# A change to a kernel

A Trainium2 kernel in raw Bass. Each change is traced through the code before it is run; then its result is given, and at the end why.

## The inputs

From the reference program:

~~~python
kernel_name = 'mk_conv_seq_d2_conv_nchw16_r2_356d16'
_drawn_inputs = setup_inputs
def setup_inputs(seed: int=0):
    np.random.seed(seed)
    _w = jnp.asarray
    def _rec_inputs():
        import jax
        import jax.numpy as jnp
        _gk = jax.random.key(seed)
        x = -7.109e-05 + 0.9999 * jax.random.normal(jax.random.fold_in(_gk, 1), (1, 16, 1024, 1024), jnp.float32)
        return x
    x = _rec_inputs()
    def _L0_conv_setup():
        import jax, jax.numpy as jnp
        import numpy as np
        EPS = 1e-06
        key = jax.random.key(seed)
        k0, k1, k2 = jax.random.split(key, 3)
        B, H, S, MW = (1, 16, 1024, 32)
        x = jax.random.normal(k0, (B, H, S, S), dtype=jnp.float32)
        W1 = jax.random.normal(k1, (1, MW), dtype=jnp.float32)
        b1 = jnp.zeros((MW,), dtype=jnp.float32)
        W2 = jax.random.normal(k2, (MW, H), dtype=jnp.float32) * (1.0 / np.sqrt(MW))
        b2 = jnp.zeros((H,), dtype=jnp.float32)
        c = jnp.float32(0.1)
        L_multiplier = jnp.float32(1.0)
        init_L = jnp.float32(512.0)
        return {'x': x, 'W1': W1, 'b1': b1, 'W2': W2, 'b2': b2, 'c': c, 'L_multiplier': L_multiplier, 'init_L': init_L}
    _L0_conv_all = _L0_conv_setup()
    _L0_conv_in = {k: v for k, v in _L0_conv_all.items() if k in ('W1', 'b1', 'W2', 'b2', 'c', 'L_multiplier', 'init_L')}
    del _L0_conv_all
    def _L1_conv_setup():
        import jax, jax.numpy as jnp
        import numpy as np
        B, N, T, S = (1, 16, 1024, 1024)
        G, I = (1, 2)
        M = N // G
        key = jax.random.key(seed)
        ks = jax.random.split(key, 8)
        return {'inputs': jax.random.normal(ks[0], (B, N, T, S), dtype=jnp.float32), 'qw1': jax.random.normal(ks[1], (B, T, G, I, M), dtype=jnp.float32) * 0.05, 'qw2': jax.random.normal(ks[2], (B, T, G, I, M), dtype=jnp.float32) * 0.05, 'kw1': jax.random.normal(ks[3], (B, S, G, I, M), dtype=jnp.float32) * 0.05, 'kw2': jax.random.normal(ks[4], (B, S, G, I, M), dtype=jnp.float32) * 0.05, 'qdd': jax.random.normal(ks[5], (B, T, G, M), dtype=jnp.float32) * 0.05, 'kdd': jax.random.normal(ks[6], (B, S, G, M), dtype=jnp.float32) * 0.05, 'w': jax.random.normal(ks[7], (G, M, M), dtype=jnp.float32) * 0.02}
    _L1_conv_all = _L1_conv_setup()
    _L1_conv_in = {k: v for k, v in _L1_conv_all.items() if k in ('qw1', 'qw2', 'kw1', 'kw2', 'qdd', 'kdd', 'w')}
    del _L1_conv_all
    return {'x': x, 'L0_conv_W1': _L0_conv_in['W1'], 'L0_conv_b1': _L0_conv_in['b1'], 'L0_conv_W2': _L0_conv_in['W2'], 'L0_conv_b2': _L0_conv_in['b2'], 'L0_conv_c': _L0_conv_in['c'], 'L0_conv_L_multiplier': _L0_conv_in['L_multiplier'], 'L0_conv_init_L': _L0_conv_in['init_L'], 'L1_conv_qw1': _L1_conv_in['qw1'], 'L1_conv_qw2': _L1_conv_in['qw2'], 'L1_conv_kw1': _L1_conv_in['kw1'], 'L1_conv_kw2': _L1_conv_in['kw2'], 'L1_conv_qdd': _L1_conv_in['qdd'], 'L1_conv_kdd': _L1_conv_in['kdd'], 'L1_conv_w': _L1_conv_in['w']}
def setup_inputs(seed=0):
    import zlib
    import numpy as np
    out = dict(_drawn_inputs(seed))
    spreads = {'L0_conv_b1': (0.0, 0.1), 'L0_conv_b2': (0.0, 0.1)}
    factors = {'L1_conv_qw1': 4.033, 'L1_conv_qw2': 4.011, 'L1_conv_kw1': 3.98, 'L1_conv_kw2': 3.996}
    for name, (base, spread) in spreads.items():
        noise = np.random.default_rng([zlib.crc32(name.encode()), seed]).standard_normal(out[name].shape)
        drawn = base * np.exp(spread * noise) if base else spread * noise
        out[name] = jnp.asarray(drawn.astype(out[name].dtype))
    for name, factor in factors.items():
        out[name] = (out[name] * factor).astype(out[name].dtype)
    return out
~~~

## The kernel

This version passes the check below. Lines that stand in the diff are not repeated here, as marked.

~~~python
import concourse.bass as bass
from concourse import mybir
F32 = mybir.dt.float32
ALU = mybir.AluOpType
ACT = mybir.ActivationFunctionType
P = 128
H = 16
S = 1024
W = 128
BLOCKS = S // W
REGIONS = S // W
HALF = REGIONS // 2
GS = 2
GROUPS = BLOCKS // GS
GP = H * GS
HID = 32
SLOTS = P // HID
ROWS = 8
TILES = W // ROWS
COLS = ROWS * W
BANK = 512
# ... lines 22 to 37 stand in the diff
    a_mats = nc.dram_tensor("a_mats", (REGIONS, CHUNKS, H, H, CHUNK), F32, kind="Internal").ap()
    b_mats = nc.dram_tensor("b_mats", (BLOCKS, H, H, W), F32, kind="Internal").ap()
    from contextlib import ExitStack
    with ExitStack() as ctx:
        def sb(name, shape):
            return ctx.enter_context(nc.sbuf_tensor(name, shape, F32))
        def sem(name):
            return ctx.enter_context(nc.semaphore(name))
        y = sb("y", [P, W // 2, W, 2])
        x_stage = sb("x_stage", [P, XSLOTS, XROWS, W])
        mixed = sb("mixed", [P, W, W])
        mats_b = sb("mats_b", [P, GS * H * W])
        mats_a = [sb(f"mats_a{i}", [P, GS * H * CHUNK]) for i in range(2)]
        hidden = sb("hidden", [P, RING, COLS])
        log_table = sb("log_table", [P, TABLE])
        row_scale = sb("row_scale", [P, S])
        w2_blocks = sb("w2_blocks", [P, 2, P])
        w2_rows = sb("w2_rows", [P, H])
        ident = sb("ident", [P, P])
        a_inputs = sb("a_inputs", [P, 896])
        w1_col = sb("w1_col", [P, 1])
        b1_col = sb("b1_col", [P, 1])
        b2_col = sb("b2_col", [P, 2])
        relu_b1 = sb("relu_b1", [P, 1])
        zero_col = sb("zero_col", [P, 1])
        slot_col = sb("slot_col", [P, 1])
        c_col = sb("c_col", [P, 1])
        thr_col = sb("thr_col", [P, 3])
        spare_b = mixed[:].rearrange("p t s -> p (t s)")
        spare_a = hidden[:].rearrange("p r c -> p (r c)")
        comp = {"a": spare_a[:, 0:2048], "b": spare_b[:, 0:2048]}
        term = {"a": spare_a[:, 2048:4096], "b": spare_b[:, 2048:4096]}
        turned = {"a": spare_a[:, 2048:4096], "b": spare_b[:, 4096:6144]}
        first = {"a": a_inputs[:, 0:256], "b": spare_b[:, 6144:6400]}
        second = {"a": a_inputs[:, 256:512], "b": spare_b[:, 6400:6656]}
        diag = {"a": a_inputs[:, 512:640], "b": spare_b[:, 6656:6784]}
        w_eye = a_inputs[:, 640:896]
        main = ctx.enter_context(nc.psum_tensor("main", [P, 2, COLS], F32))
        bias = ctx.enter_context(nc.psum_tensor("bias", [P, 2, COLS], F32))
        weights_in = {"a": sem("weights_in_a"), "b": sem("weights_in_b")}
        consts_in = sem("consts_in")
        w2_in = sem("w2_in")
        w1_in = sem("w1_in")
        b2_in = sem("b2_in")
        zeroed = sem("zeroed")
        mats_zeroed = sem("mats_zeroed")
        indices_made = sem("indices_made")
        ident_made = sem("ident_made")
        dve_step = sem("dve_step")
        w2_placed = sem("w2_placed")
        logs_wanted = sem("logs_wanted")
        logs_made = sem("logs_made")
        tables_made = sem("tables_made")
        comp_made = sem("comp_made")
        a_transposed = sem("a_transposed")
        a_turned = sem("a_turned")
        mats_out = {"a": sem("mats_out_a"), "b": sem("mats_out_b")}
        relu_b1_made = sem("relu_b1_made")
        table_loaded = sem("table_loaded")
        const_bias_made = sem("const_bias_made")
        const_bias_read = sem("const_bias_read")
        x_in = [sem(f"x_in{i}") for i in range(XSLOTS)]
        a_in = [sem(f"a_in{i}") for i in range(2)]
        b_in = sem("b_in")
        nd_ready = sem("nd_ready")
        hidden_ready = sem("hidden_ready")
        hidden_used = sem("hidden_used")
        y_ready = sem("y_ready")
        y_const_ready = sem("y_const_ready")
        main_ready = sem("main_ready")
        main_taken = sem("main_taken")
# ... lines 109 to 155 stand in the diff
        @block.sync
        def _(sp):
            def load_compact(part, v1, v2, vd):
                for dst, src in ((first[part], v1), (second[part], v2)):
                    sp.dma_start(dst.rearrange("p (b i) -> p b i", b=BLOCKS),
                                 src.rearrange("o (b p) g i m -> p (o b) (g i m)", p=P)).then_inc(weights_in[part], DMA)
                sp.dma_start(diag[part].rearrange("p (b m) -> p b m", b=BLOCKS),
                             vd.rearrange("o (b p) g m -> p (o b) (g m)", p=P)).then_inc(weights_in[part], DMA)
# ... lines 164 to 170 stand in the diff
                t0 = k * W + i * XROWS
                for b in range(BLOCKS):
                    sp.dma_start(of_block(x_stage, XSLOTS * XROWS * W, b, slot * XROWS * W, [[1, XROWS * W]]),
                                 x[0, :, t0:t0 + XROWS, b * W:(b + 1) * W]).then_inc(x_in[slot], DMA)
            def load_mats_a(q):
                if q >= 2:
                    sp.wait_ge(main_ready, a_tiles_through(q - 2))
                for b in range(BLOCKS):
                    sp.dma_start(of_block(mats_a[q % 2], GS * H * CHUNK, b, b % GS * CHUNK, [[GS * CHUNK, H], [1, CHUNK]]),
                                 a_mats[q // CHUNKS, q % CHUNKS]).then_inc(a_in[q % 2], DMA)
            def load_mats_b():
                for b in range(BLOCKS):
                    sp.dma_start(of_block(mats_b, GS * H * W, b, b % GS * W, [[GS * W, H], [1, W]]),
                                 b_mats[b]).then_inc(b_in, DMA)
            def save_mats(part):
                for half in range(2):
                    sp.wait_ge(main_taken if part == "b" else a_turned, half + 1)
                    src = turned[part][:, half * COLS:(half + 1) * COLS]
                    m = slice(half * (H // 2), (half + 1) * (H // 2))
                    if part == "b":
                        dst = b_mats[:, m].rearrange("b m n j -> (m n) b j")
                        src = src.rearrange("p (b j) -> p b j", b=BLOCKS)
                    else:
                        dst = a_mats[:, :, m].rearrange("k c m n e -> (m n) (k c) e")
                        src = src.rearrange("p (kc e) -> p kc e", e=CHUNK)
                    sp.dma_start(dst, src).then_inc(mats_out[part], DMA)
            sp.dma_start(c_col[:], c.partition_broadcast(P)).then_inc(consts_in, DMA)
            sp.dma_start(thr_col[:, 0:1], L_mult.partition_broadcast(P)).then_inc(consts_in, DMA)
            sp.dma_start(thr_col[:, 1:2], init_L.partition_broadcast(P)).then_inc(consts_in, DMA)
            for col, vector in ((w1_col, W1), (b1_col, b1)):
                sp.dma_start(col[:, 0:1], bass.AP(vector.tensor, vector.offset, [[0, SLOTS], [1, HID], [1, 1]]))\
                    .then_inc(w1_in, DMA)
            sp.dma_start(w2_rows[:], bass.AP(W2.tensor, W2.offset, [[0, SLOTS], [H, HID], [1, H]])).then_inc(w2_in, DMA)
            for g in range(GROUPS):
                sp.dma_start(b2_col[GP * g:GP * (g + 1), 0:1],
                             bass.AP(b2.tensor, b2.offset, [[1, H], [0, GS], [1, 1]])).then_inc(b2_in, DMA)
            load_compact("b", kw1, kw2, kdd)
            load_x(0)
            load_x(1)
            load_compact("a", qw1, qw2, qdd)
            sp.dma_start(w_eye, w.rearrange("g m n -> g (m n)").partition_broadcast(P)).then_inc(weights_in["a"], DMA)
            for q in range(2, XSLOTS):
                load_x(q)
            save_mats("b")
            sp.wait_ge(mats_out["b"], 2 * DMA)
            sp.wait_ge(mats_zeroed, 3)
            load_mats_b()
            for q in range(XSLOTS, XCHUNKS + XSLOTS):
                load_x(q)
            save_mats("a")
            sp.wait_ge(mats_out["a"], 2 * DMA)
# ... lines 222 to 242 stand in the diff
                           allow_small_or_imprecise_dtypes=True).then_inc(indices_made, 1)
            pool.wait_ge(indices_made, 1)
            for q in range(SLOTS):
                nc.gpsimd.iota(slot_col[HID * q:HID * (q + 1), :], pattern=[[1, 1]], base=W * q,
                               channel_multiplier=0, allow_small_or_imprecise_dtypes=True).then_inc(indices_made, 1)
            pool.wait_ge(indices_made, SLOTS + 1)
            nc.gpsimd.memset(ident[:], 0.0).then_inc(ident_made, 1)
            pool.wait_ge(ident_made, 1)
            nc.gpsimd.affine_select(out=ident[:], in_=ident[:], compare_op=ALU.not_equal, fill=1.0, base=0,
                                    pattern=[[-1, P]], channel_multiplier=1).then_inc(ident_made, 1)
            pool.wait_ge(ident_made, 2)
            for i in range(2):
                nc.gpsimd.memset(mats_a[i][:], 0.0).then_inc(mats_zeroed, 1)
            pool.wait_ge(tables_made, 1)
            pool.wait_ge(logs_made, 2)
            for k in range(REGIONS):
# ... lines 259 to 272 stand in the diff
                            hidden_tile(h).rearrange("p (j s) -> p j s", j=ROWS),
                            bass.AP(logs.tensor, logs.offset, [list(logs.ap[0]), [1, ROWS], [1, W]]),
                            bass.AP(scales.tensor, scales.offset, [list(scales.ap[0]), [1, ROWS], [0, W]]),
                            ALU.mult).then_inc(nd_ready, 1)
        @block.scalar
        def _(act):
            act.wait_ge(zeroed, 1)
            nc.scalar.activation(relu_b1[:], zero_col[:], ACT.Ln, bias=1.0).then_inc(table_loaded, 1)
            act.wait_ge(logs_wanted, 1)
            nc.scalar.activation(row_scale[:, 0:W], row_scale[:, 0:W], ACT.Ln, bias=1.0, scale=c_col[:, 0:1])\
                .then_inc(logs_made, 1)
            act.wait_ge(logs_wanted, 2)
            nc.scalar.activation(log_table[:], log_table[:], ACT.Ln, bias=1.0, scale=c_col[:, 0:1]).then_inc(logs_made, 1)
            nc.scalar.activation(row_scale[:, W:], row_scale[:, W:], ACT.Ln, bias=1.0, scale=c_col[:, 0:1])\
                .then_inc(logs_made, 1)
            act.wait_ge(w1_in, 2 * DMA)
            act.wait_ge(table_loaded, 1)
# ... lines 290 to 317 stand in the diff
                    if k == 0:
# ... lines 319 to 346 stand in the diff
            def step(instruction):
                steps[0] += 1
                instruction.then_inc(dve_step, 1)
                dve.wait_ge(dve_step, steps[0])
            def absolute(ap):
                return dve.scalar_tensor_tensor(out=ap, in0=ap, scalar=-1.0, in1=ap, op0=ALU.mult, op1=ALU.max)
            dve.memset(zero_col[:], 0.0).then_inc(zeroed, 1)
            dve.memset(w2_blocks[:], 0.0).then_inc(zeroed, 1)
            dve.wait_ge(consts_in, 3 * DMA)
            step(absolute(c_col[:]))
            step(dve.tensor_tensor(thr_col[:, 2:3], thr_col[:, 0:1], thr_col[:, 1:2], ALU.mult))
            step(absolute(thr_col[:, 2:3]))
            dve.wait_ge(indices_made, SLOTS + 1)
            dve.tensor_scalar(row_scale[:, 0:W], log_table[:, W - 1:2 * W - 1], thr_col[:, 2:3], None, ALU.max)\
               .then_inc(logs_wanted, 1)
            step(dve.tensor_scalar(row_scale[:, W:], log_table[:, 2 * W - 1:], thr_col[:, 2:3], None, ALU.max))
            dve.tensor_scalar(log_table[:], log_table[:], slot_col[:, 0:1], 0.0, ALU.subtract, ALU.max)\
               .then_inc(logs_wanted, 1)
            dve.wait_ge(w2_in, DMA)
            dve.wait_ge(zeroed, 2)
            for q in range(SLOTS):
                at = q // GS * GP + q % GS
                rows_q = w2_rows[HID * q:HID * (q + 1), :]
                dve.tensor_copy(bass.AP(w2_blocks, HID * q * 2 * P + at, [[2 * P, HID], [P + P // 2, 2], [GS, H]]),
                                rows_q.unsqueeze(1).to_broadcast([HID, 2, H])).then_inc(w2_placed, 1)
            def square(ap):
                return ap.rearrange("p (b m n) -> p b m n", b=BLOCKS, m=H)
            def rank_one(part, i, dst):
                shape = [P, BLOCKS, H, H]
                u = first[part].rearrange("p (b i m) -> p b i m", b=BLOCKS, i=2)[:, :, i, :]
                v = second[part].rearrange("p (b i m) -> p b i m", b=BLOCKS, i=2)[:, :, i, :]
                return dve.tensor_tensor(square(dst), u.unsqueeze(3).to_broadcast(shape),
                                         v.unsqueeze(2).to_broadcast(shape), ALU.mult)
            def diagonal(ap, blocks):
                return bass.AP(ap.tensor, ap.offset, [list(ap.ap[0]), [H * H, blocks], [H + 1, H]])
            def compact(part):
                dve.wait_ge(weights_in[part], DMA * (3 + (part == "a")))
                if part == "a":
                    eye = diagonal(w_eye, 1)
                    step(dve.tensor_scalar(eye, eye, 1.0, None, ALU.add))
                rank_one(part, 0, comp[part])
                step(rank_one(part, 1, term[part]))
                step(dve.tensor_tensor(comp[part], comp[part], term[part], ALU.add))
                if part == "a":
                    whole = comp[part].rearrange("p (b f) -> p b f", b=BLOCKS)
                    step(dve.tensor_tensor(whole, whole, w_eye.unsqueeze(1).to_broadcast([P, BLOCKS, H * H]), ALU.add))
                on = diagonal(comp[part], BLOCKS)
                dve.tensor_tensor(on, on, diag[part].rearrange("p (b m) -> p b m", b=BLOCKS), ALU.add)\
                   .then_inc(comp_made, 1)
            def invert(part):
                step(dve.tensor_scalar(row_scale[:, part], row_scale[:, part], EPS, None, ALU.add))
                step(dve.reciprocal(row_scale[:, part], row_scale[:, part]))
                dve.tensor_scalar(row_scale[:, part], row_scale[:, part], w1_col[:, 0:1], None, ALU.mult)\
                   .then_inc(tables_made, 1)
            dve.wait_ge(logs_made, 1)
            dve.wait_ge(w1_in, 2 * DMA)
            invert(slice(0, W))
            dve.wait_ge(b2_in, GROUPS * DMA)
            step(dve.tensor_copy(b2_col[:, 1:2], b2_col[:, 0:1]))
            dve.wait_ge(const_bias_made, 1)
            dve.tensor_tensor(b2_col[P // 2:, 1:2], b2_col[P // 2:, 0:1], bias[P // 2:, 1, 0:1], ALU.add)\
               .then_inc(const_bias_read, 1)
            dve.wait_ge(const_bias_read, 1)
            compact("b")
            def finish_tile(k, T):
# ... lines 412 to 449 stand in the diff
            compact("a")
            for half in range(2):
# ... lines 452 to 462 stand in the diff
                pe.wait_ge(comp_made, 1 + (part == "a"))
                for half in range(2):
                    for b in range(BLOCKS):
                        at = (2 * b + half) * P
                        mm = pe.transpose(psum[:, half, b * P:(b + 1) * P], comp[part][:, at:at + P], ident[:])
                    mm.then_inc(ready, 1)
            pe.wait_ge(ident_made, 2)
            pe.wait_ge(w2_placed, SLOTS)
            pe.wait_ge(relu_b1_made, 1)
            for g in range(2):
                mm = pe.matmul(bias[:, 1, 0:1], w2_blocks[:, g, :], relu_b1[:, 0:1], start=(g == 0), stop=(g == 1))
            mm.then_inc(const_bias_made, 1)
            pe.wait_ge(const_bias_read, 1)
            def of_group(g):
# ... lines 477 to 524 stand in the diff
                    pe.wait_ge(y_const_ready, (k + 1) * XCHUNKS)
                if k == 0:
                    pe.wait_ge(b_in, PER_LOAD)
                for C in range(TILES):
# ... lines 529 to 539 stand in the diff
def kernel(**inputs):
    import numpy as np
    import concourse.bacc as bacc
    from concourse.bass_utils import run_bass_kernel_spmd
    nc = bacc.Bacc("TRN2", target_bir_lowering=False, num_devices=1, dynamic_dma_scratch_size=SMALL_SCRATCH)
    arrays, args = {}, []
    for name in _INS:
        a = np.ascontiguousarray(inputs[name])
        if a.ndim < 2 and a.size == 1:
            a = a.reshape(1, 1)
        arrays[f"in_{name}"] = a
        args.append(nc.dram_tensor(f"in_{name}", a.shape, mybir.dt.from_np(a.dtype), kind="ExternalInput").ap())
    result = nc.dram_tensor("out_mixed", (1, H, S, S), F32, kind="ExternalOutput").ap()
    build(nc, *args, result)
    r = run_bass_kernel_spmd(nc, [arrays], core_ids=[0])
    return r.results[0]["out_mixed"]
~~~

## The check

Each version is built for the chip and then run in the instruction-level simulator with its race detector on. The run must end, and the outputs must be finite and agree with the reference within bounds. A version can fail by a data race, a semaphore race, a deadlock, NaN or inf, wrong values, a read of memory that it has not written, or a refusal by the build. The simulator fills memory that was never written with NaN and refuses most reads of bytes that still belong to an earlier tile.

## Change 1, to the kernel above

~~~diff
--- before.py
+++ after.py
@@ -22,16 +22,17 @@
 CHUNK = 32
 CHUNKS = W // CHUNK
 TPC = CHUNK // ROWS
-XROWS = 16
-XTILES = XROWS // ROWS
+SET = CHUNK // 2
+XROWS = SET
 XCHUNKS = W // XROWS
 XSLOTS = 5
-LAG = 6
+LAG = 4
 RING = 4
 SETUP_TILES = 2
 TABLE = S + W - 1
 DMA = 16
 PER_LOAD = BLOCKS * DMA
+PER_STORE = 2 * BLOCKS * DMA
 EPS = 1e-6
 SMALL_SCRATCH = 1024
 def build(nc, x, W1, b1, W2, b2, c, L_mult, init_L, qw1, qw2, kw1, kw2, qdd, kdd, w, out):
@@ -109,47 +110,55 @@
         out_done = [sem(f"out_done{i}") for i in range(CHUNKS)]
         def groups_of(k):
             return 1 if k < HALF else 2
-        def hidden_index(k, T, g):
+        def bias_row(n):
+            return n // TPC * CHUNK + (n % 2) * SET + (n % TPC // 2) * ROWS
+        def hidden_index(k, n, g):
             before = sum(TILES * groups_of(r) for r in range(k))
-            return before + T * groups_of(k) + g
-        def row_by_row(k, T, g):
-            return groups_of(k) == 2 and g == 1 and T % 4 == 3
-        def nd_count(k, T, g):
-            return 1 + sum(not row_by_row(r, U, f) for r in range(k + 1) for U in range(TILES)
-                           for f in range(groups_of(r)) if (r, U, f) < (k, T, g))
+            return before + n * groups_of(k) + g
         def hidden_tile(index):
             return hidden[:, index % RING, :]
         def b_tile(k, C):
             return SETUP_TILES + k * (2 * TILES) + C
         def a_tile(k, T):
             return SETUP_TILES + k * (2 * TILES) + TILES + T
-        def bias_index(k, T):
-            return k * TILES + T
+        def bias_index(k, n):
+            return k * TILES + n
         def chunk_index(k, cc):
             return k * CHUNKS + cc
         def a_tiles_through(q):
             return a_tile(q // CHUNKS, (q % CHUNKS) * TPC + TPC - 1) + 1
-        def x_index(k, T):
-            return k * XCHUNKS + T // XTILES
-        def x_landed(k, T):
-            q = x_index(k, T)
+        def x_index(k, row):
+            return k * XCHUNKS + row // XROWS
+        def x_landed(k, row):
+            q = x_index(k, row)
             return x_in[q % XSLOTS], (q // XSLOTS + 1) * PER_LOAD
+        def bias_done(q):
+            k, i = q // XCHUNKS, q % XCHUNKS
+            return bias_index(k, i // 2 * TPC + 2 + i % 2) + 1
         low_half, high_half = slice(0, P // 2), slice(P // 2, P)
+        def place(t):
+            h, a, r, e = t // 64, t // 32 % 2, t // 16 % 2, t % 16
+            return 32 * r + 16 * a + e, h
         def y_rows(into, first_row, n):
-            return y[into, first_row % (W // 2):first_row % (W // 2) + n, :, first_row // (W // 2)]
-        def x_rows(of, k, T, top, n):
-            at = T % XTILES * ROWS + top
-            return x_stage[of, x_index(k, T) % XSLOTS, at:at + n, :]
+            i, h = place(first_row)
+            return y[into, i:i + n, :, h]
+        def x_rows(of, k, first_row, n):
+            at = first_row % XROWS
+            return x_stage[of, x_index(k, first_row) % XSLOTS, at:at + n, :]
         def mixed_place(t):
-            return 2 * (t % (W // 2)) + t // (W // 2)
+            i, h = place(t)
+            return 2 * i + h
         def mixed_rows(first_row, n):
             return bass.AP(mixed, mixed_place(first_row) * W, [[W * W, P], [2 * W, n], [1, W]])
+        def tile_row(T, r):
+            return T // TPC * CHUNK + r * SET + T % TPC * (ROWS // 2)
         def of_block(tensor, pitch, b, offset, dims):
             start = (b // GS) * GP + b % GS
             return bass.AP(tensor, start * pitch + offset, [[GS * pitch, H]] + dims)
-        def store_block(eng, k, cc, b):
-            return eng.dma_start(out[0, :, k * W + cc * CHUNK:k * W + (cc + 1) * CHUNK, b * W:(b + 1) * W],
-                                 of_block(mixed, W * W, b, mixed_place(cc * CHUNK) * W, [[2 * W, CHUNK], [1, W]]))
+        def store_set(eng, k, cc, b, r):
+            first_row = cc * CHUNK + r * SET
+            return eng.dma_start(out[0, :, k * W + first_row:k * W + first_row + SET, b * W:(b + 1) * W],
+                                 of_block(mixed, W * W, b ^ (GS * r), mixed_place(first_row) * W, [[2 * W, SET], [1, W]]))
         def phase_steps():
             return [(s if s < TILES else None, s - LAG if s >= LAG else None) for s in range(TILES + LAG)]
         block = ctx.enter_context(nc.Block())
@@ -164,7 +173,7 @@
             def load_x(q):
                 k, i = q // XCHUNKS, q % XCHUNKS
                 if q >= XSLOTS:
-                    sp.wait_ge(y_ready, (q - XSLOTS + 1) * XTILES)
+                    sp.wait_ge(y_ready, bias_done(q - XSLOTS))
                     if (q - XSLOTS) // XCHUNKS < HALF:
                         sp.wait_ge(y_const_ready, q - XSLOTS + 1)
                 slot = q % XSLOTS
@@ -222,21 +231,17 @@
             load_mats_a(0)
             load_mats_a(1)
             for k in range(REGIONS):
-                for s, (T, U) in enumerate(phase_steps()):
+                for T, n in phase_steps():
                     if T is not None and T % TPC == TPC - 1:
                         q = chunk_index(k, T // TPC) + 2
                         if q < REGIONS * CHUNKS:
                             load_mats_a(q)
-                    if T is not None and T % TPC == TPC - 1:
-                        sp.wait_ge(main_taken, a_tile(k, T) + 1)
-                        for b in range(BLOCKS):
-                            store_block(sp, k, T // TPC, b).then_inc(out_done[T // TPC], DMA)
-                    if U is not None and U % XTILES == XTILES - 1:
-                        q = x_index(k + 1, U) + XSLOTS
+                    if n is not None and n % TPC >= 2:
+                        q = x_index(k + 1, bias_row(n)) + XSLOTS
                         if q < REGIONS * XCHUNKS:
                             load_x(q)
             for cc in range(CHUNKS):
-                sp.wait_ge(out_done[cc], REGIONS * PER_LOAD)
+                sp.wait_ge(out_done[cc], REGIONS * PER_STORE)
         @block.gpsimd
         def _(pool):
             nc.gpsimd.iota(log_table[:], pattern=[[1, TABLE]], base=-(W - 1), channel_multiplier=0,
@@ -259,14 +264,12 @@
                 if k == 1:
                     pool.wait_ge(tables_made, 2)
                     pool.wait_ge(mats_out["a"], 2 * DMA)
-                for T in range(TILES):
+                for n in range(TILES):
                     for g in range(groups_of(k)):
-                        if row_by_row(k, T, g):
-                            continue
-                        h = hidden_index(k, T, g)
+                        h = hidden_index(k, n, g)
                         if h >= RING:
                             pool.wait_ge(hidden_used, h - RING + 1)
-                        t0 = k * W + T * ROWS
+                        t0 = k * W + bias_row(n)
                         logs = log_table[:, t0 - SLOTS * W * g:t0 - SLOTS * W * g + ROWS]
                         scales = row_scale[:, t0:t0 + ROWS]
                         nc.gpsimd.tensor_tensor(
@@ -290,28 +293,18 @@
             nc.scalar.activation(relu_b1[:], b1_col[:], ACT.Relu).then_inc(relu_b1_made, 1)
             nc.scalar.activation(mats_b[:], zero_col[:].to_broadcast([P, GS * H * W]), ACT.Copy)\
                 .then_inc(mats_zeroed, 1)
-            def make_hidden(k, T):
+            def make_hidden(k, n):
                 for g in range(groups_of(k)):
-                    h = hidden_index(k, T, g)
-                    if row_by_row(k, T, g):
-                        act.wait_ge(hidden_used, h - RING + 1)
-                        t0 = k * W + T * ROWS
-                        for j in range(ROWS):
-                            at = t0 - SLOTS * W * g + j
-                            one = nc.scalar.activation(hidden_tile(h)[:, j * W:(j + 1) * W], log_table[:, at:at + W],
-                                                       ACT.Relu, bias=b1_col[:, 0:1], scale=row_scale[:, t0 + j:t0 + j + 1])
-                        one.then_inc(hidden_ready, 1)
-                    else:
-                        act.wait_ge(nd_ready, nd_count(k, T, g))
-                        nc.scalar.activation(hidden_tile(h), hidden_tile(h), ACT.Relu, bias=b1_col[:, 0:1])\
-                            .then_inc(hidden_ready, 1)
-            def add_const_bias(k, T):
-                landed, count = x_landed(k, T)
+                    h = hidden_index(k, n, g)
+                    act.wait_ge(nd_ready, h + 1)
+                    nc.scalar.activation(hidden_tile(h), hidden_tile(h), ACT.Relu, bias=b1_col[:, 0:1])\
+                        .then_inc(hidden_ready, 1)
+            def add_const_bias(k, row):
+                landed, count = x_landed(k, row)
                 act.wait_ge(landed, count)
-                top = T // XTILES * XROWS
                 if k:
-                    act.wait_ge(main_ready, a_tile(k - 1, T) + 1)
-                nc.scalar.activation(y_rows(high_half, top, XROWS), x_rows(high_half, k, T // XTILES * XTILES, 0, XROWS),
+                    act.wait_ge(main_ready, a_tile(k - 1, row // CHUNK * TPC + TPC - 1) + 1)
+                nc.scalar.activation(y_rows(high_half, row, XROWS), x_rows(high_half, k, row, XROWS),
                                      ACT.Identity, bias=b2_col[high_half, 1:2]).then_inc(y_const_ready, 1)
             def take_b(k, C):
                 if C == 0:
@@ -319,28 +312,37 @@
                         act.wait_ge(mats_out["b"], 2 * DMA)
                     else:
                         for cc in range(CHUNKS):
-                            act.wait_ge(out_done[cc], k * PER_LOAD)
+                            act.wait_ge(out_done[cc], k * PER_STORE)
                 act.wait_ge(main_ready, b_tile(k, C) + 1)
-                nc.scalar.activation(mixed[:, :, C * ROWS:(C + 1) * ROWS],
-                                     main[:, C % 2, :].rearrange("p (s t) -> p t s", s=ROWS),
+                nc.scalar.activation(mixed[:, :, C * ROWS:(C + 1) * ROWS].rearrange("p (r t) s -> p r t s", r=2),
+                                     main[:, C % 2, :].rearrange("p (r s t) -> p r t s", r=2, s=ROWS),
                                      ACT.Copy).then_inc(main_taken, 1)
-            for T in range(TILES):
-                make_hidden(0, T)
-                if T == 0:
+            for n in range(TILES):
+                make_hidden(0, n)
+                if n == 0:
                     act.wait_ge(const_bias_read, 1)
-                if T % XTILES == XTILES - 1:
-                    add_const_bias(0, T)
+                if n % TPC == TPC - 1:
+                    for r in range(2):
+                        add_const_bias(0, n // TPC * CHUNK + r * SET)
             for k in range(REGIONS):
                 for C in range(TILES):
                     take_b(k, C)
                 for s in range(TILES + LAG):
                     if k + 1 < REGIONS:
-                        U = s - LAG + 1
-                        if 0 <= U < TILES:
-                            make_hidden(k + 1, U)
-                        U = s - LAG
-                        if groups_of(k + 1) == 1 and U >= 0 and U % XTILES == XTILES - 1:
-                            add_const_bias(k + 1, U)
+                        n = s - LAG + 1
+                        if 0 <= n < TILES:
+                            make_hidden(k + 1, n)
+                        n = s - LAG
+                        if groups_of(k + 1) == 1 and n >= 0 and n % TPC == TPC - 1:
+                            for r in range(2):
+                                add_const_bias(k + 1, n // TPC * CHUNK + r * SET)
+                    if TPC <= s < TILES + TPC:
+                        cc, part = s // TPC - 1, s % TPC
+                        if part == 0:
+                            act.wait_ge(main_taken, a_tile(k, s - 1) + 1)
+                        for b in range(2 * part, 2 * part + 2):
+                            for r in range(2):
+                                store_set(act, k, cc, b, r).then_inc(out_done[cc], DMA)
         @block.vector
         def _(dve):
             steps = [0]
@@ -412,38 +414,43 @@
                 if T == 0:
                     dve.wait_ge(main_taken, b_tile(k, TILES - 1) + 1)
                 dve.wait_ge(main_ready, a_tile(k, T) + 1)
-                at = mixed_rows(T * ROWS, ROWS)
-                dve.tensor_tensor(at, main[:, T % 2, :].rearrange("p (t s) -> p t s", t=ROWS), at, ALU.add).then_inc(main_taken, 1)
+                for r in range(2):
+                    at = mixed_rows(tile_row(T, r), ROWS // 2)
+                    add = dve.tensor_tensor(at, main[:, T % 2, r * BANK:(r + 1) * BANK]
+                                            .rearrange("p (t s) -> p t s", s=W), at, ALU.add)
+                add.then_inc(main_taken, 1)
             def falling(half, first_col, first_partition, partitions, n_rows):
                 return bass.AP(bias, first_partition * 2 * COLS + half * COLS + first_col + W - 1,
                                [[2 * COLS, partitions], [W, n_rows], [-1, W]])
-            def add_bias(k, T):
-                landed, count = x_landed(k, T)
+            def add_bias(k, n):
+                row = bias_row(n)
+                landed, count = x_landed(k, row)
                 dve.wait_ge(landed, count)
                 groups = groups_of(k)
-                dve.wait_ge(hidden_used, hidden_index(k, T, groups - 1) + 1)
-                row = T * ROWS
+                dve.wait_ge(hidden_used, hidden_index(k, n, groups - 1) + 1)
+                if k:
+                    dve.wait_ge(main_ready, a_tile(k - 1, n // TPC * TPC + n % TPC // 2 * 2 + 1) + 1)
                 if groups == 2:
-                    dve.scalar_tensor_tensor(out=y_rows(slice(0, P), row, ROWS), in0=falling(T % 2, 0, 0, P, ROWS),
-                                             scalar=b2_col[:, 0:1], in1=x_rows(slice(0, P), k, T, 0, ROWS),
+                    dve.scalar_tensor_tensor(out=y_rows(slice(0, P), row, ROWS), in0=falling(n % 2, 0, 0, P, ROWS),
+                                             scalar=b2_col[:, 0:1], in1=x_rows(slice(0, P), k, row, ROWS),
                                              op0=ALU.add, op1=ALU.add).then_inc(y_ready, 1)
                 else:
-                    for n in range(2):
-                        top = n * (ROWS // 2)
+                    for half in range(2):
+                        top = row + half * (ROWS // 2)
                         add = dve.scalar_tensor_tensor(
-                            out=y_rows(low_half, row + top, ROWS // 2),
-                            in0=falling(T % 2, n * BANK, n * (P // 2), P // 2, ROWS // 2),
-                            scalar=b2_col[low_half, 0:1], in1=x_rows(low_half, k, T, top, ROWS // 2),
+                            out=y_rows(low_half, top, ROWS // 2),
+                            in0=falling(n % 2, half * BANK, half * (P // 2), P // 2, ROWS // 2),
+                            scalar=b2_col[low_half, 0:1], in1=x_rows(low_half, k, top, ROWS // 2),
                             op0=ALU.add, op1=ALU.add)
                     add.then_inc(y_ready, 1)
-            for T in range(TILES):
-                add_bias(0, T)
-                if T == 1:
+            for n in range(TILES):
+                add_bias(0, n)
+                if n == 1:
                     for half in range(2):
                         dve.wait_ge(main_ready, half + 1)
                         dve.tensor_copy(turned["b"][:, half * COLS:(half + 1) * COLS], main[:, half, :])\
                            .then_inc(main_taken, 1)
-                if T == 4:
+                if n == 4:
                     dve.wait_ge(logs_made, 3)
                     invert(slice(W, S))
             dve.wait_ge(hidden_used, TILES)
@@ -452,11 +459,11 @@
                 dve.wait_ge(a_transposed, half + 1)
                 dve.tensor_copy(turned["a"][:, half * COLS:(half + 1) * COLS], bias[:, half, :]).then_inc(a_turned, 1)
             for k in range(REGIONS):
-                for T, U in phase_steps():
+                for T, n in phase_steps():
                     if T is not None:
                         finish_tile(k, T)
-                    if U is not None and k + 1 < REGIONS:
-                        add_bias(k + 1, U)
+                    if n is not None and k + 1 < REGIONS:
+                        add_bias(k + 1, n)
         @block.tensor
         def _(pe):
             def transposes(part, psum, ready):
@@ -477,48 +484,49 @@
                 return slice(GP * g, GP * (g + 1))
             def weights(tensor, g, n, at):
                 return bass.AP(tensor, GP * g * GP * n + at, [[GP * n, GP], [n, GP]])
-            def staggered(j, g):
-                return (j + (ROWS // 2) * (g % 2)) % ROWS
             def a_rows(k, T):
                 q = chunk_index(k, T // TPC)
                 if T % TPC == 0:
                     pe.wait_ge(a_in[q % 2], (q // 2 + 1) * PER_LOAD)
                 pe.wait_ge(main_taken, a_tile(k, T) - 1)
-                for i in range(ROWS):
-                    for g in range(GROUPS):
-                        j = staggered(i, g)
-                        t = T * ROWS + j
-                        mm = pe.matmul(main[of_group(g), T % 2, j * W:(j + 1) * W],
-                                       weights(mats_a[q % 2], g, CHUNK, T % TPC * ROWS + j),
-                                       y[of_group(g), t % (W // 2), :, t // (W // 2)], start=True, stop=True)
+                for e in range(ROWS // 2):
+                    for r in range(2):
+                        t = tile_row(T, r) + e
+                        i, h = place(t)
+                        at = r * BANK + e * W
+                        for g in range(GROUPS):
+                            mm = pe.matmul(main[of_group(g ^ r), T % 2, at:at + W],
+                                           weights(mats_a[q % 2], g, CHUNK, t % CHUNK),
+                                           y[of_group(g), i, :, h], start=True, stop=True)
                 mm.then_inc(main_ready, 1)
             def b_columns(k, C):
                 pe.wait_ge(main_taken, b_tile(k, C) - 1)
-                for i in range(ROWS):
-                    for g in range(GROUPS):
-                        j = staggered(i, g)
-                        mm = pe.matmul(main[of_group(g), C % 2, j * W:(j + 1) * W],
-                                       weights(mats_b, g, W, C * ROWS + j),
-                                       y[of_group(g), :, C * ROWS + j, :], start=True, stop=True)
+                for j in range(ROWS):
+                    for r in range(2):
+                        at = r * BANK + j * (W // 2)
+                        for g in range(GROUPS):
+                            mm = pe.matmul(main[of_group(g ^ r), C % 2, at:at + W // 2],
+                                           weights(mats_b, g, W, C * ROWS + j),
+                                           y[of_group(g), r * 32:r * 32 + 32, C * ROWS + j, :], start=True, stop=True)
                 mm.then_inc(main_ready, 1)
-            def bias_tile(k, T):
+            def bias_tile(k, n):
                 groups = groups_of(k)
-                if bias_index(k, T) >= 2:
-                    pe.wait_ge(y_ready, bias_index(k, T) - 1)
-                if bias_index(k, T) in (TILES, TILES + 1):
+                if bias_index(k, n) >= 2:
+                    pe.wait_ge(y_ready, bias_index(k, n) - 1)
+                if bias_index(k, n) in (TILES, TILES + 1):
                     pe.wait_ge(a_turned, 2)
-                pe.wait_ge(hidden_ready, hidden_index(k, T, groups - 1) + 1)
+                pe.wait_ge(hidden_ready, hidden_index(k, n, groups - 1) + 1)
                 for at in range(0, COLS, BANK):
                     for g in range(groups):
                         into = low_half if (g if groups == 2 else at // BANK) == 0 else high_half
-                        mm = pe.matmul(bias[into, T % 2, at:at + BANK], w2_blocks[:, g, P // 2 * g:P // 2 * (g + 1)],
-                                       hidden_tile(hidden_index(k, T, g))[:, at:at + BANK], start=True, stop=True)
+                        mm = pe.matmul(bias[into, n % 2, at:at + BANK], w2_blocks[:, g, P // 2 * g:P // 2 * (g + 1)],
+                                       hidden_tile(hidden_index(k, n, g))[:, at:at + BANK], start=True, stop=True)
                         if at == COLS - BANK:
                             mm.then_inc(hidden_used, 1)
-            for T in range(TILES):
-                if T == 2:
+            for n in range(TILES):
+                if n == 2:
                     transposes("b", main, main_ready)
-                bias_tile(0, T)
+                bias_tile(0, n)
             for k in range(REGIONS):
                 pe.wait_ge(y_ready, bias_index(k, TILES - 1) + 1)
                 if groups_of(k) == 1:
@@ -529,11 +537,11 @@
                     b_columns(k, C)
                     if k == 0 and C == 8:
                         transposes("a", bias, a_transposed)
-                for T, U in phase_steps():
+                for T, n in phase_steps():
                     if T is not None:
                         a_rows(k, T)
-                    if U is not None and k + 1 < REGIONS:
-                        bias_tile(k + 1, U)
+                    if n is not None and k + 1 < REGIONS:
+                        bias_tile(k + 1, n)
 _INS = ["x", "L0_conv_W1", "L0_conv_b1", "L0_conv_W2", "L0_conv_b2", "L0_conv_c", "L0_conv_L_multiplier",
         "L0_conv_init_L", "L1_conv_qw1", "L1_conv_qw2", "L1_conv_kw1", "L1_conv_kw2", "L1_conv_qdd", "L1_conv_kdd",
         "L1_conv_w"]
~~~

### Trace

1. The hunks, in order.
 - Constants: `SET`=16, `XROWS`=16 as before, `LAG` 6 to 4, `PER_STORE`=2\*8\*16=256.
 - Helpers: `bias_row`, `place`, `tile_row`, `bias_done`, `store_set`. `row_by_row` and `nd_count` go. `y` and `mixed` get a new row order.
 - SP: `load_x` waits on `bias_done`; stores leave SP; x reloads sit at `n % TPC >= 2`; the final wait uses `PER_STORE`.
 - Pool: every hidden tile comes from Pool, at `bias_row(n)`.
 - ACT: `make_hidden`, `add_const_bias` and `take_b` are re-indexed, and ACT issues the stores.
 - DVE: `finish_tile` becomes two adds; `add_bias` gains a `main_ready` wait.
 - PE: `a_rows` and `b_columns` send group g to quadrant `g ^ r`; `bias_tile` is renamed only.

2. Is `place` a bijection? With t = 64h+32a+16r+e, i = 32r+16a+e. Row 0 gives (0,0), 16 gives (32,0), 32 gives (16,0), 64 gives (0,1), 127 gives (63,1). Each 16-row set is contiguous in i, and every `y_rows` call stays in one set: 8 rows from offset 0 or 8, 4 rows from 0, 4, 8 or 12, or all 16. It closes.

3. Do the eight-row bias tiles cover a region? `bias_row` for n=0..3 is 0, 16, 8, 24; n=4 is 32; n=15 is 96+16+8=120. All 16 tiles cover 128 rows once. The last tile of set i is n = i//2\*4+2+i%2, exactly `bias_done`: i=0 gives count 3, i=7 gives 16.

4. B mixing. `y[of_group(g), r * 32:r * 32 + 32, col, :]` is 32×2=64 elements in order (i,h). It lands at `r * BANK + j * (W // 2)`; j=7 ends at 512, inside the bank. `take_b` reads (r s t) and writes mixed position 64r+t, with t=2i'+h. `mixed_place` is 2i+h = 64r+2i'+h, which is equal. The ACT operands have three free dims. `rank_one` in this code uses as many on DVE; the Trainium skill describes operands as 4-D patterns, so the shape is legal.

5. A mixing. `tile_row(T, r)` for T=5 is 32+4=36 for r=0 and 52 for r=1. The bank offset `r * BANK + e * W` ends at 512 in each bank. The weight column is `t % CHUNK`: 4..7 and 20..23. `finish_tile` adds bank r into `mixed_rows(tile_row(T, r), 4)`, stride 2W, matching consecutive i. Both halves use quadrant `g ^ r`. T=15 reaches rows 108..111 and 124..127. The values agree.

6. Does the store read the right partitions? Block b of set r lies in group (b//2)^r, and `b ^ (GS * r)` flips bit 1 only: b=5, r=1 gives 7, group 3, start partition 97. Block 5 sits at 64+1 in y, and group 2 maps to 3, giving 97. Right.

7. Can different row tiles collide in a PSUM bank? Bank r, quadrant c is always written from row tile c^r, in both `a_rows` and `b_columns`. The Trainium skill's PSUM page measures the error for different row tiles in one bank × quadrant, though it also quotes a stricter bank-wide vendor rule for row tiles. The old code is no proof, but its `staggered` order already sent groups 0 and 2 to one bank close together. The new order puts four there, in four quadrants. The measured condition is never met; some risk stays with the stricter wording. Each matmul in `a_rows` and `b_columns` is start and stop, so clearing written bits damages no partial sum.

8. Can `y` be overwritten while PE reads it? For n=0,1 the rows are offsets 0..7, used by tiles 0 and 1; `add_bias` waits for tile 1. For n=2,3 it waits for tile 3; n=15 gives tile 15. ACT rewrites whole sets only after tile `row // CHUNK * TPC + TPC - 1`. The b columns are earlier on PE, where matmuls complete in order. Closed by the two `main_ready` waits.

9. Does `LAG`=4 jam PE, DVE and ACT? At s=4, PE does a tile 4 then bias tile 0; DVE finishes tile 4, then needs tile 1 for `add_bias(k+1,0)`. In general n=s-4 needs at most tile s-3. ACT makes hidden s-3. With two groups, Pool needs `hidden_used` through tile n-2, which is s-5, issued by PE at step s-1. No cycle.

10. Hidden counts. All tiles now raise `nd_ready`, in index order, so `h + 1` is exact. Pool waits `h - RING + 1` before reuse: h=4 waits 1, h=16 waits 13 plus `mats_out["a"]`. `t0 - 512` is nonnegative, since group 1 exists only from k=4.

11. x slots. The first load inside the region loop is x_index(1,8)+5 = 13; the preload ended at 12. It waits `y_ready` for n=2 of region 1 and `y_const_ready` 9. ACT delivers the ninth at s=7, while SP stands at s=6. ACT needs tile 3 and hidden 4, and PE's tiles 4..7 use chunk 1, already loaded. At s=18, SP waits on const index 6, given at s=19; its x was loaded earlier. In setup, q=5 waits counts 3 and 1, available after n=3; q=12 waits 16 and 8, all x up to 7 being loaded before. Each slot has its own semaphore and is reissued only after its readers.

12. Stores. s=4..19 gives cc 0..3 and part 0..3; each part stores two blocks × two sets, so 16 stores × 16 = 256 = `PER_STORE`. The last trip, s=19, is inside `TILES + LAG`=20. Part 0 waits `main_taken` ≥ a_tile(k,s-1)+1, which covers the chunk's four tiles. Later DVE adds touch other chunks' mixed rows. Region k+1's `take_b` waits for all four `out_done` at (k+1)\*256 before writing `mixed`.

13. `main_taken` is raised by both ACT and DVE. Could ACT's b increment stand in for DVE's tile 15? Before `take_b(k+1,0)`, ACT has waited for tile 15 at s=16. In the other direction, `finish_tile` at T=0 waits b tile 15. So no wait is met by the wrong engine. Of the two DVE adds per tile only the second increments; VectorE is strict FIFO and by the Trainium skill the next op does not start until the pipe drains, so the count covers both.

14. Setup aliases. compact a waits `hidden_used` 16 before using the hidden ring, and the b half of `mixed` is guarded by `mats_out["b"]`. `main_taken` reaches 2 at n==1, PE having transposed before bias tile 2. No order changed there. Buffer sizes are unchanged, and ACT may issue plain DMAs.

15. Weighing: no fault was found. The riskiest new access is the swapped-quadrant PSUM write in `a_rows` and `b_columns`, closed by the fixed pairing c^r per bank. Next is the ACT store of `mixed`, closed by `act.wait_ge(main_taken, a_tile(k, s - 1) + 1)`. The forecast is a pass.

Verdict before the run: it passes the check (chance of passing: 86 in 100).

### Result

The version passed the check. It also gave the right result on a Trainium2 chip.

## Why change 1 passed

A near version failed with a data race:

~~~text
PsumBankConflict: PSUM bank conflict (core 0): PE WRITE(main) and the earlier PE WRITE(main) both use PSUM bank 1, partitions 0-31, and nothing orders them: the earlier instruction is PE instruction #80 and engine PE is only synchronized with PE instructions through #50. PSUM collision: two Tensor Engine matmuls from different row tiles (stationary operands at SBUF partitions 32 and 0, tiling mode 32x32) write the same PSUM bank quadrant (partitions 0-31 and 0-31) without ordering. The PE array runs different row tiles of one tiling mode concurrently; on trn2 this is NRT error 1004 (PSUM_COLLISION) at 4 or more fp32 columns per matmul and silently wrong sums at 1-2 columns.
[cut]
~~~

From that version to this one:

~~~diff
--- before.py
+++ after.py
@@ -315,6 +315,6 @@
                             act.wait_ge(out_done[cc], k * PER_STORE)
                 act.wait_ge(main_ready, b_tile(k, C) + 1)
-                nc.scalar.activation(mixed[:, :, C * ROWS:(C + 1) * ROWS],
-                                     main[:, C % 2, :].rearrange("p (s t) -> p t s", s=ROWS),
+                nc.scalar.activation(mixed[:, :, C * ROWS:(C + 1) * ROWS].rearrange("p (r t) s -> p r t s", r=2),
+                                     main[:, C % 2, :].rearrange("p (r s t) -> p r t s", r=2, s=ROWS),
                                      ACT.Copy).then_inc(main_taken, 1)
             for n in range(TILES):
@@ -504,10 +504,9 @@
                 for j in range(ROWS):
                     for r in range(2):
-                        col = (j + r * (ROWS // 2)) % ROWS
-                        at = col * W + r * (W // 2)
+                        at = r * BANK + j * (W // 2)
                         for g in range(GROUPS):
                             mm = pe.matmul(main[of_group(g ^ r), C % 2, at:at + W // 2],
-                                           weights(mats_b, g, W, C * ROWS + col),
-                                           y[of_group(g), r * 32:r * 32 + 32, C * ROWS + col, :], start=True, stop=True)
+                                           weights(mats_b, g, W, C * ROWS + j),
+                                           y[of_group(g), r * 32:r * 32 + 32, C * ROWS + j, :], start=True, stop=True)
                 mm.then_inc(main_ready, 1)
             def bias_tile(k, n):
~~~

The easiest place to break was the PSUM write in `b_columns`. Group `g` now writes quadrant `g ^ r`, so two row tiles share each quadrant. `at = r * BANK + j * (W // 2)` ties `r` to the bank. In each bank, quadrant c then receives only row tile c^r, and `a_rows` uses the same pairing through `r * BANK + e * W`.

The near version had `col = (j + r * (ROWS // 2)) % ROWS` and `at = col * W + r * (W // 2)`. With r=1, j=0, `at` is 576: bank 1, and group 1 writes partitions 0-31 from row tile 32. With r=0, j=4, `at` is 512: bank 1 again, and group 0 writes partitions 0-31 from row tile 0. Nothing orders the two. The message names that bank, those partitions and stationary operands at 32 and 0. The earlier write in the message, PE instruction #80, is j=3 of r=1; j=0..2 of r=1 write that bank and quadrant before it too.

`take_b` reads the new layout through `"p (r s t) -> p r t s"`. The kernel before the change was protected by writing group `g` only to quadrant `g`.

The deciding rule, that different row tiles of one tiling mode must not write one bank × quadrant unordered, is in the message and on the Trainium skill's PSUM page.

The trace in hindsight. The forecast was right. Step 7 decided it: "Bank r, quadrant c is always written from row tile c^r" is the property the near version lacked. Steps 4 and 5 checked the layouts that go with it.

Step 13 is false in "the next op does not start until the pipe drains". The Trainium skill's VectorE page adds that "A next op that is not held starts earlier" and that the drain is not a data-visibility fence. Strict FIFO is the part of that argument that remains.

Step 7 left the vendor's bank-wide wording open. The correct chip result shows no harm in that run, but does not refute the wording. The pass also bears out the counts in steps 9 to 12.

To carry over. When matmul groups are redirected to other PSUM quadrants, list for each bank × quadrant which row tiles write it over the whole inner loop. An offset that rotates columns across a bank boundary can bring a second row tile into the same quadrant.
